# First raw-Bass version of the fused layernorm, ReLU and masked graph-attention kernel: five engine programs in nested hardware loops, with hand-written semaphores

A Trainium2 kernel in raw Bass, reviewed for correctness before it was run.

## The reference

~~~python
import numpy as np
import jax
import jax.numpy as jnp
def _softmax(x, axis=-1):
    return jax.nn.softmax(x, axis=axis)
def _gelu(x):
    return jax.nn.gelu(x, approximate=True)
def _silu(x):
    return jax.nn.silu(x)
def _sigmoid(x):
    return jax.nn.sigmoid(x)
def _layernorm(x, axis=-1, eps=1e-5):
    m = jnp.mean(x, axis=axis, keepdims=True)
    v = jnp.var(x, axis=axis, keepdims=True)
    return (x - m) / jnp.sqrt(v + eps)
def _scatter_add(tgt, idx, src, axis=0):
    return tgt.at[idx].add(src)
def _segment_sum(src, seg, n):
    return jax.ops.segment_sum(src, seg, n)
kernel_name = 'mk_adj_preln_d1_adj_256_915fe2'
def setup_inputs(seed: int = 0):
    np.random.seed(seed)
    _w = jnp.asarray
    def _rec_inputs():
        import jax
        import jax.numpy as jnp
        _gk = jax.random.key(seed)
        x = -0.0005207 + 1.001 * jax.random.normal(jax.random.fold_in(_gk, 1), (8192, 256), jnp.float32)
        _w = (1.0 + jnp.arange(8192, dtype=jnp.float32)) ** -0.5
        _w = _w / _w.mean()
        _pij = jnp.clip(0.00195312 * _w[:, None] * _w[None, :], 0.0, 1.0)
        _a = jax.random.uniform(jax.random.fold_in(_gk, 2), (8192, 8192)) < _pij
        adj = _a.astype(jnp.int32)
        return x, adj
    x, adj = _rec_inputs()
    def _L0_gnn_setup():
        import jax, jax.numpy as jnp
        import numpy as np
        N, D = (8192, 256)
        NEG_BIG = -9000000000000000.0
        key = jax.random.key(seed)
        k1, k2, k3 = jax.random.split(key, 3)
        h = jax.random.normal(k1, (N, D), dtype=jnp.float32)
        adj = jax.random.randint(k2, (N, N), 0, 2, dtype=jnp.int32)
        bound = np.sqrt(6.0 / (2 * D + 1)).astype(np.float32)
        a = jax.random.uniform(k3, (2 * D, 1), dtype=jnp.float32, minval=-bound, maxval=bound)
        return {'h': h, 'adj': adj, 'a': a}
    _L0_gnn_all = _L0_gnn_setup()
    _L0_gnn_in = {k: v for k, v in _L0_gnn_all.items() if k in ('a', )}
    del _L0_gnn_all
    return {
        "x": x,
        "adj": adj,
        "L0_gnn_a": _L0_gnn_in["a"],
    }
def reference(x, adj, L0_gnn_a):
    import jax
    import jax.numpy as jnp
    def _L0_gnn_ref(h, adj, a):
        import jax, jax.numpy as jnp
        import numpy as np
        N, D = (8192, 256)
        NEG_BIG = -9000000000000000.0
        d = h.shape[1]
        h1 = h @ a[:d]
        h2 = h @ a[d:]
        e = jax.nn.leaky_relu(h1 + h2.T, negative_slope=0.01)
        attention = jnp.where(adj > 0, e, NEG_BIG)
        attention = jax.nn.softmax(attention, axis=1)
        return attention @ h
    h = jnp.maximum(_layernorm(x, axis=-1), 0.0)
    x = x + _L0_gnn_ref(h, adj, L0_gnn_a)
    return x
_drawn_inputs = setup_inputs
def setup_inputs(seed=0):
    import zlib
    import numpy as np
    out = dict(_drawn_inputs(seed))
    spreads = {}
    factors = {}
    for name, (base, spread) in spreads.items():
        noise = np.random.default_rng([zlib.crc32(name.encode()), seed]).standard_normal(out[name].shape)
        drawn = base * np.exp(spread * noise) if base else spread * noise
        out[name] = jnp.asarray(drawn.astype(out[name].dtype))
    for name, factor in factors.items():
        out[name] = (out[name] * factor).astype(out[name].dtype)
    return out
~~~

## The kernel

A first version; none has passed the check yet.

The kernel computes x + softmax(mask(leaky_relu(h1 + h2ᵀ))) @ h in one pass, with h = relu(layernorm(x)) kept in SBUF as float32r high and low parts. The exponential is factored into per-row and per-column terms, so each weight is a max of a product and a floor, multiplied by the mask. Adjacency is converted to signed fp8 bytes, transposed four bytes per fp32 word on TensorE, and tested by sign on VectorE. Block 0 interleaves the normalisation prologue with attention; later blocks overlap evacuation, the denominators, the residual add and preparation of the next block's row factors.

~~~python
import concourse.bass as bass
from concourse import mybir
from contextlib import ExitStack
def masked_graph_attention(nc, x, adj, a, out):
    f32, f32r, i32, i8 = mybir.dt.float32, mybir.dt.float32r, mybir.dt.int32, mybir.dt.int8
    f8 = mybir.dt.float8e5
    ALU = mybir.AluOpType
    ACT = mybir.ActivationFunctionType
    ds = bass.ds
    P = 128
    N, D = x.shape
    G = 4
    BLK = P * G
    NB = N // BLK
    NI = NB // 2
    NT = N // P
    CI, PI = 2, 4
    CB, PB = CI * NI, PI * NI
    NTOT = NB * NI
    PAIR = 2 * BLK
    WC = D + 2
    HL, LL = 4, 2
    PS = 128
    EPS = 1e-5
    SLOPE = 0.01
    HEADROOM = 35.0
    x_v = x.rearrange("(c p e) d -> c p (e d)", p=P, e=G)
    out_v = out.rearrange("(c p e) d -> c p (e d)", p=P, e=G)
    adj_v = adj.rearrange("(b p t) j -> b p t j", p=P, t=G)
    a_row = a.rearrange("k o -> o k")
    ctx = ExitStack()
    with ctx:
        def sb(name, shape, dt):
            return ctx.enter_context(nc.sbuf_tensor(name, shape, dt))
        def pb(name, shape, dt):
            return ctx.enter_context(nc.psum_tensor(name, shape, dt))
        def sem(name):
            return ctx.enter_context(nc.semaphore(name))
        h_hi = sb("h_hi", [P, NT, WC], f32r)
        h_lo = sb("h_lo", [P, NT, WC], f32r)
        adj_in = sb("adj_in", [P, CI, G, BLK], i32)
        mask8 = sb("mask8", [P, CI, G, BLK], f8)
        mask_words = mask8[:, :, :, :].rearrange("p c t j -> p (c t j)").bitcast(f32).rearrange(
            "p (c t w) -> p c t w", c=CI, t=G)
        E = sb("E", [P, PAIR], f32)
        W = sb("W", [P, 2, PAIR], f32)
        w_hi = sb("w_hi", [P, HL, PAIR], f32r)
        w_lo = sb("w_lo", [P, LL, PAIR], f32r)
        r_rep = sb("r_rep", [P, 2, BLK], f32)
        rb = sb("rb", [P, G, P], f32)
        ident = sb("ident", [P, P], f32)
        ones = sb("ones", [P, P], f32)
        a_rep = sb("a_rep", [P, 2 * D], f32)
        xb = sb("xb", [P, G, D], f32)
        hb = sb("hb", [P, G, D], f32)
        hsum = hb[:, 0, :]
        stage = sb("stage", [P, G, WC], f32)
        hacc = stage[:, :, 0:D]
        r_all = sb("r_all", [P, NT], f32)
        q_all = sb("q_all", [P, NT], f32)
        bst = sb("bst", [P, G, 6], f32)
        mv = sb("mv", [P, G, 2], f32)
        rstd = sb("rstd", [P, G], f32)
        mhalf = sb("mhalf", [P, G], f32)
        h12 = sb("h12", [P, 2, G], f32)
        anorm = sb("anorm", [P, 2], f32)
        nshift = sb("nshift", [P, 2], f32)
        nsum = sb("nsum", [P, 1], f32)
        floor = sb("floor", [P, 1], f32)
        eps = sb("eps", [P, G], f32)
        d_now = sb("d_now", [P, G], f32)
        half = sb("half", [P, 2], f32)
        zrow = sb("zrow", [P, G], f32)
        den = sb("den", [P, G], f32)
        rinv = sb("rinv", [P, G], f32)
        acc = pb("acc", [P, G, 512], f32)
        T = pb("T", [P, CI, BLK], f32)
        T8 = T[:, :, :].rearrange("p c w -> p (c w)").bitcast(i8).rearrange("p (c i e) -> p c e i", c=CI, e=G)
        rep = pb("rep", [P, BLK], f32)
        hs_ps = pb("hs_ps", [P, 512], f32)
        junk = hs_ps[:, 0:D]
        s_a = sem("a_loaded")
        s_adj = [sem(f"adj_loaded{i}") for i in range(CI)]
        s_x = sem("x_loaded")
        s_const = sem("constants_ready")
        s_pool = sem("pool_step")
        s_mask = sem("mask_ready")
        s_T = sem("mask_transposed")
        s_e = sem("e_ready")
        s_w = sem("w_ready")
        s_hi = sem("hi_ready")
        s_lo = sem("lo_ready")
        s_lop = sem("lo_pool_ready")
        s_used = sem("pair_used")
        s_acc = sem("acc_done")
        s_free = sem("acc_evacuated")
        s_den = sem("den_step")
        s_rinv = sem("rinv_ready")
        s_fin = sem("finish_step")
        s_o = sem("out_ready")
        s_stored = sem("out_stored")
        s_rb = sem("rb_ready")
        s_rep = sem("rep_ready")
        s_rr = sem("r_rep_ready")
        s_bn = sem("bn_done")
        s_st = sem("stats_ready")
        s_rs = sem("rstd_ready")
        s_z = sem("normed")
        s_h = sem("h_ready")
        s_s = sem("scores_ready")
        s_ex = sem("exps_ready")
        s_hacc = sem("hacc_done")
        s_g = sem("scaled_ready")
        s_hh = sem("h_hi_ready")
        s_hl = sem("h_lo_ready")
        s_an = sem("a_squares")
        s_ns = sem("nshift_ready")
        s_fl = sem("floor_ready")
        s_hp = sem("hsum_psum_ready")
        s_hs = sem("hsum_ready")
        block = ctx.enter_context(nc.Block())
        def run(eng, iteration):
            def one(b, first_block, last_block):
                iteration(b, 0, first_block, last_block, True, False)
                with eng.Fori(1, NI - 1) as it:
                    iteration(b, it, first_block, last_block, False, False)
                iteration(b, NI - 1, first_block, last_block, False, True)
            one(0, True, False)
            with eng.Fori(1, NB - 1) as b:
                one(b, False, False)
            one(NB - 1, False, True)
        @block.sync
        def _(sp):
            def load_x(c):
                sp.dma_start(xb[:, :, :].rearrange("p e d -> p (e d)"), x_v[c]).then_inc(s_x, 16)
            def load_adj(b, it, kc, wait):
                n = b * NI + it
                if wait:
                    sp.wait_ge(s_mask, n * CI + kc - 1)
                sp.dma_start(adj_in[:, kc, :, :], adj_v[b, :, :, ds((it * CI + kc) * BLK, BLK)]).then_inc(
                    s_adj[kc], 16)
            def residual(b):
                if not isinstance(b, int) or b > 0:
                    sp.wait_ge(s_stored, 16 * b)
                else:
                    sp.wait_ge(s_z, NB)
                sp.dma_start(xb[:, :, :].rearrange("p e d -> p (e d)"), x_v[b]).then_inc(s_x, 16)
            def store(b):
                sp.wait_ge(s_o, b + 1)
                sp.dma_start(out_v[b], xb[:, :, :].rearrange("p e d -> p (e d)")).then_inc(s_stored, 16)
            def iteration(b, it, first_block, last_block, first, last):
                for kc in range(CI):
                    if first_block:
                        c = it * CI + kc
                        if not (first and kc == 0):
                            sp.wait_ge(s_z, c)
                        load_x(c)
                        if first and kc == 0:
                            sp.dma_start(a_rep[:, :], a_row.partition_broadcast(P)).then_inc(s_a, 16)
                    load_adj(b, it, kc, not (first_block and first))
                if first and not first_block:
                    residual(b - 1)
                if last and not first_block:
                    store(b - 1)
            run(sp, iteration)
            residual(NB - 1)
            store(NB - 1)
            sp.wait_ge(s_stored, 16 * NB)
        @block.gpsimd
        def _(pool):
            nc.gpsimd.memset(ident[:], 0.0).then_inc(s_pool, 1)
            nc.gpsimd.memset(ones[:], 1.0)
            nc.gpsimd.memset(mhalf[:], -0.5)
            nc.gpsimd.memset(half[:], 0.5)
            nc.gpsimd.memset(eps[:], EPS)
            nc.gpsimd.memset(hacc, 0.0)
            nc.gpsimd.memset(h_hi[:, :, D + 1:WC].bitcast(f32), 0.0)
            nc.gpsimd.memset(h_lo[:, :, D + 1:WC].bitcast(f32), 0.0)
            pool.wait_ge(s_pool, 1)
            nc.gpsimd.affine_select(out=ident[:], in_=ident[:], compare_op=ALU.not_equal, fill=1.0, base=0,
                                    pattern=[[-1, P]], channel_multiplier=1).then_inc(s_const, 1)
            pool.wait_ge(s_const, 1)
            pool.wait_ge(s_an, 1)
            nc.gpsimd.tensor_tensor(nshift[:], anorm[:], half[:], ALU.pow).then_inc(s_pool, 1)
            pool.wait_ge(s_pool, 2)
            nc.gpsimd.tensor_scalar(anorm[:], nshift[:], -(1.0 - SLOPE) * float(D) ** 0.5, HEADROOM,
                                    ALU.mult, ALU.add).then_inc(s_pool, 1)
            pool.wait_ge(s_pool, 3)
            nc.gpsimd.tensor_scalar(nshift[:], anorm[:], 0.0, None, ALU.min).then_inc(s_pool, 1)
            pool.wait_ge(s_pool, 4)
            nc.gpsimd.tensor_tensor(nsum[:], nshift[:, 0:1], nshift[:, 1:2], ALU.add).then_inc(s_ns, 1)
            def norm(c):
                pool.wait_ge(s_st, c + 1)
                if not isinstance(c, int) or c > 0:
                    pool.wait_ge(s_z, c)
                nc.gpsimd.tensor_tensor(rstd[:], mv[:, :, 1], eps[:], ALU.add).then_inc(s_pool, 1)
                pool.wait_ge(s_pool, 5 + c)
                nc.gpsimd.tensor_tensor(rstd[:], rstd[:], mhalf[:], ALU.pow).then_inc(s_rs, 1)
            def scale(c):
                pool.wait_ge(s_h, c + 1)
                nc.gpsimd.tensor_tensor(hacc, hacc, hb[:, :, :], ALU.add).then_inc(s_hacc, 1)
                pool.wait_ge(s_ex, c + 1)
                pool.wait_ge(s_hacc, c + 1)
                nc.gpsimd.tensor_tensor(hb[:, :, :], hb[:, :, :], d_now[:].unsqueeze(2).to_broadcast([P, G, D]),
                                        ALU.mult).then_inc(s_g, 1)
            def spread_r(b):
                if isinstance(b, int) and b == 0:
                    pool.wait_ge(s_ex, 1)
                else:
                    pool.wait_ge(s_rep, b)
                pool.wait_ge(s_const, 1)
                nc.gpsimd.tensor_copy(rb[:, :, :], r_all[:, ds(G * b, G)].unsqueeze(2).to_broadcast([P, G, P])
                                      ).then_inc(s_rb, 1)
            def subtract(g, k, early):
                pool.wait_ge(s_hi, g + 1)
                if not early:
                    pool.wait_ge(s_used, g + 1 - LL)
                nc.gpsimd.tensor_tensor(w_lo[:, k % LL, PAIR - PS:PAIR], W[:, k % 2, PAIR - PS:PAIR],
                                        w_hi[:, k % HL, PAIR - PS:PAIR].bitcast(f32), ALU.subtract).then_inc(s_lop, 1)
            def finish(b):
                pool.wait_ge(s_rinv, b + 1)
                pool.wait_ge(s_x, 16 * (NB + b + 1))
                if isinstance(b, int) and b == 0:
                    pool.wait_ge(s_hs, 1)
                for t in range(G):
                    u = stage[:, t, 0:D]
                    nc.gpsimd.tensor_tensor(hb[:, 1, :], hsum, zrow[:, t:t + 1].to_broadcast([P, D]), ALU.mult).then_inc(s_fin, 1)
                    pool.wait_ge(s_fin, 3 * (G * b + t) + 1)
                    nc.gpsimd.tensor_tensor(u, u, hb[:, 1, :], ALU.add).then_inc(s_fin, 1)
                    pool.wait_ge(s_fin, 3 * (G * b + t) + 2)
                    nc.gpsimd.tensor_tensor(hb[:, 2, :], u, rinv[:, t:t + 1].to_broadcast([P, D]), ALU.mult).then_inc(s_fin, 1)
                    pool.wait_ge(s_fin, 3 * (G * b + t) + 3)
                    last = nc.gpsimd.tensor_tensor(xb[:, t, :], xb[:, t, :], hb[:, 2, :], ALU.add)
                last.then_inc(s_o, 1)
            def iteration(b, it, first_block, last_block, first, last):
                n = b * NI + it
                if first and not last_block and first_block:
                    norm(0)
                    scale(0)
                    spread_r(0)
                    norm(1)
                    scale(1)
                for k in range(PI):
                    if first_block and not last:
                        c = it * CI + k // 2 + 2
                        if k % 2 == 0:
                            norm(c)
                        else:
                            scale(c)
                    subtract(n * PI + k, k, first_block and first and k < LL)
                if first and not first_block:
                    finish(b - 1)
                if last and not last_block:
                    spread_r(b + 1)
            run(pool, iteration)
            finish(NB - 1)
        @block.scalar
        def _(act):
            act.wait_ge(s_ns, 1)
            nc.scalar.activation(floor[:], nsum[:], ACT.Exp).then_inc(s_fl, 1)
            def relu(c):
                act.wait_ge(s_s, c + 1)
                hf = hb[:, :, :].rearrange("p e d -> p (e d)")
                nc.scalar.activation(hf, hf, ACT.Relu).then_inc(s_h, 1)
            def exps(c):
                k = ds(G * c, G)
                act.wait_ge(s_s, c + 1)
                nc.scalar.activation(r_all[:, k], h12[:, 0, :], ACT.Exp, bias=nshift[:, 0:1], scale=1.0 - SLOPE)
                nc.scalar.activation(q_all[:, k], h12[:, 1, :], ACT.Exp, bias=nshift[:, 1:2], scale=1.0 - SLOPE)
                nc.scalar.activation(d_now[:], h12[:, 1, :], ACT.Exp, scale=SLOPE).then_inc(s_ex, 1)
            def round_h(c):
                act.wait_ge(s_g, c + 1)
                act.wait_ge(s_ex, c + 1)
                nc.scalar.activation(h_hi[:, ds(G * c, G), 0:D], hb[:, :, :], ACT.Copy)
                nc.scalar.activation(h_hi[:, ds(G * c, G), D], d_now[:], ACT.Copy).then_inc(s_hh, 1)
            def convert(n, kc, wait):
                act.wait_ge(s_adj[kc], 16 * (n + 1))
                if wait:
                    act.wait_ge(s_T, n * CI + kc - 1)
                act.wait_ge(s_fl, 1)
                nc.scalar.activation(mask8[:, kc, :, :].rearrange("p t j -> p (t j)"),
                                     adj_in[:, kc, :, :].rearrange("p t j -> p (t j)"),
                                     ACT.Copy, bias=-0.5, scale=1.0, saturate=False).then_inc(s_mask, 1)
            def round_w(g, k, wait):
                act.wait_ge(s_w, g + 1)
                if wait:
                    act.wait_ge(s_used, g + 1 - HL)
                nc.scalar.activation(w_hi[:, k % HL, :], W[:, k % 2, :], ACT.Copy).then_inc(s_hi, 1)
            def copy_r(b):
                act.wait_ge(s_rep, b + 1)
                if not isinstance(b, int) or b > 1:
                    act.wait_ge(s_w, (b - 1) * PB)
                nc.scalar.activation(r_rep[:, b % 2, :], rep[:, :], ACT.Copy).then_inc(s_rr, 1)
            def evacuate(b):
                for t in range(G):
                    if t < G - 1:
                        act.wait_ge(s_acc, (G - 1) * b + t + 1)
                    else:
                        act.wait_ge(s_used, (b + 1) * PB)
                    if t == 0:
                        if isinstance(b, int) and b == 0:
                            act.wait_ge(s_hs, 1)
                        else:
                            act.wait_ge(s_o, b)
                    nc.scalar.activation(stage[:, t, :], acc[:, t, 0:WC], ACT.Copy).then_inc(s_free, 1)
            def iteration(b, it, first_block, last_block, first, last):
                n = b * NI + it
                if first_block and first:
                    for c in range(2):
                        exps(c)
                        relu(c)
                        if c == 0:
                            copy_r(0)
                        round_h(c)
                    convert(0, 0, False)
                for kc in range(CI):
                    if not (last_block and last and kc == 1):
                        convert(n + (kc + 1) // CI, (kc + 1) % CI, not (first_block and first and kc == 0))
                    for k in (2 * kc, 2 * kc + 1):
                        round_w(n * PI + k, k, not (first_block and first))
                        if first_block and not last:
                            c = it * CI + kc + 2
                            if k % 2 == 0:
                                exps(c)
                                relu(c)
                            else:
                                round_h(c)
                        if first and not first_block and k == 1:
                            evacuate(b - 1)
                if last and not last_block:
                    copy_r(b + 1)
                    if first_block:
                        act.wait_ge(s_hp, 1)
                        nc.scalar.activation(hsum, hs_ps[:, 0:D], ACT.Copy).then_inc(s_hs, 1)
            run(act, iteration)
            evacuate(NB - 1)
        @block.vector
        def _(dve):
            def stats(c):
                dve.wait_ge(s_x, 16 * (c + 1))
                if not isinstance(c, int) or c > 0:
                    dve.wait_ge(s_rs, c)
                for e in range(G):
                    last = nc.vector.bn_stats(bst[:, e, :], xb[:, e, :])
                last.then_inc(s_bn, 1)
                dve.wait_ge(s_bn, c + 1)
                for e in range(G):
                    last = nc.vector.bn_aggr(mv[:, e, :], bst[:, e, :])
                last.then_inc(s_st, 1)
            def normalise(c):
                dve.wait_ge(s_rs, c + 1)
                dve.wait_ge(s_st, c + 1)
                if not isinstance(c, int) or c > 0:
                    dve.wait_ge(s_hh, c)
                    dve.wait_ge(s_hl, c)
                    dve.wait_ge(s_ex, c)
                for e in range(G):
                    last = nc.vector.tensor_scalar(hb[:, e, :], xb[:, e, :], mv[:, e, 0:1], rstd[:, e:e + 1],
                                                   ALU.subtract, ALU.mult)
                last.then_inc(s_z, 1)
                dve.wait_ge(s_z, c + 1)
                for e in range(G):
                    for j in range(2):
                        last = nc.vector.scalar_tensor_tensor(junk, hb[:, e, :], 0.0, a_rep[:, j * D:(j + 1) * D],
                                                              ALU.max, ALU.mult, accum_out=h12[:, j, e:e + 1])
                last.then_inc(s_s, 1)
            def rest_h(c):
                dve.wait_ge(s_hh, c + 1)
                nc.vector.tensor_tensor(h_lo[:, ds(G * c, G), D], d_now[:],
                                        h_hi[:, ds(G * c, G), D].bitcast(f32), ALU.subtract)
                nc.vector.tensor_tensor(h_lo[:, ds(G * c, G), 0:D], hb[:, :, :],
                                        h_hi[:, ds(G * c, G), 0:D].bitcast(f32), ALU.subtract).then_inc(s_hl, 1)
            def factors(b, c, g, k):
                for u in range(2):
                    e = 2 * (k % 2) + u
                    last = nc.vector.tensor_scalar(E[:, u * BLK:(u + 1) * BLK], r_rep[:, b % 2, :],
                                                   q_all[:, ds(G * c + e, 1)], floor[:], ALU.mult, ALU.max)
                last.then_inc(s_e, 1)
            def weights(c_tot, g, k, wait):
                dve.wait_ge(s_T, c_tot + 1)
                dve.wait_ge(s_e, g + 1)
                if wait:
                    dve.wait_ge(s_lo, g - 1)
                    dve.wait_ge(s_lop, g - 1)
                kc = k // 2
                e0 = 2 * (k % 2)
                nc.vector.scalar_tensor_tensor(W[:, k % 2, :].rearrange("p (e i) -> p e i", e=2),
                                               T8[:, kc, e0:e0 + 2, :], 0.0,
                                               E[:, :].rearrange("p (e i) -> p e i", e=2),
                                               ALU.is_gt, ALU.mult).then_inc(s_w, 1)
            def subtract(g, k, early):
                dve.wait_ge(s_hi, g + 1)
                if not early:
                    dve.wait_ge(s_used, g + 1 - LL)
                nc.vector.tensor_tensor(w_lo[:, k % LL, 0:PAIR - PS], W[:, k % 2, 0:PAIR - PS],
                                        w_hi[:, k % HL, 0:PAIR - PS].bitcast(f32), ALU.subtract).then_inc(s_lo, 1)
            def denominators(b):
                dve.wait_ge(s_free, G * (b + 1))
                if not isinstance(b, int) or b > 0:
                    dve.wait_ge(s_o, b)
                nc.vector.tensor_scalar(zrow[:], stage[:, :, D], 0.0, None, ALU.is_equal).then_inc(s_den, 1)
                dve.wait_ge(s_den, 2 * b + 1)
                nc.vector.scalar_tensor_tensor(den[:], zrow[:], float(N), stage[:, :, D],
                                               ALU.mult, ALU.add).then_inc(s_den, 1)
                dve.wait_ge(s_den, 2 * b + 2)
                nc.vector.reciprocal(rinv[:], den[:]).then_inc(s_rinv, 1)
            dve.wait_ge(s_a, 16)
            for j in range(2):
                last = nc.vector.scalar_tensor_tensor(junk, a_rep[:, j * D:(j + 1) * D], 1.0,
                                                      a_rep[:, j * D:(j + 1) * D], ALU.mult, ALU.mult,
                                                      accum_out=anorm[:, j:j + 1])
            last.then_inc(s_an, 1)
            for c in range(2):
                stats(c)
                normalise(c)
                rest_h(c)
            dve.wait_ge(s_fl, 1)
            def iteration(b, it, first_block, last_block, first, last):
                n = b * NI + it
                if first:
                    dve.wait_ge(s_rr, b + 1)
                for k in range(PI):
                    kc = k // 2
                    g = n * PI + k
                    c = it * CI + kc
                    prologue = first_block and not last
                    if prologue and k % 2 == 0:
                        stats(c + 2)
                    factors(b, c, g, k)
                    if not (first_block and first and k < 2):
                        subtract(g - 2, (k + 2) % 4, first_block and first)
                    weights(n * CI + kc, g, k, not (first_block and first and k < 2))
                    if prologue and k % 2 == 0:
                        normalise(c + 2)
                    if prologue and k % 2 == 1:
                        rest_h(c + 2)
                if first and not first_block:
                    denominators(b - 1)
            run(dve, iteration)
            for k in range(2, 4):
                subtract(NTOT * PI - 4 + k, k, False)
            denominators(NB - 1)
        @block.tensor
        def _(pe):
            pe.wait_ge(s_const, 1)
            def transpose_mask(n, kc, wait):
                g = n * CI + kc
                pe.wait_ge(s_mask, g + 1)
                if wait:
                    pe.wait_ge(s_w, 2 * (g - 1))
                for t in range(G):
                    last = nc.tensor.transpose(T[:, kc, t * P:(t + 1) * P], mask_words[:, kc, t, :], ident[:])
                last.then_inc(s_T, 1)
            def lay_out_r(b):
                pe.wait_ge(s_rb, b + 1)
                if not isinstance(b, int) or b > 0:
                    pe.wait_ge(s_rr, b)
                for t in range(G):
                    last = nc.tensor.transpose(rep[:, t * P:(t + 1) * P], rb[:, t, :], ident[:])
                last.then_inc(s_rep, 1)
            def products(b, c, g, k, start, stop, fresh):
                pe.wait_ge(s_hi, g + 1)
                pe.wait_ge(s_lo, g + 1)
                pe.wait_ge(s_lop, g + 1)
                for t in range(G):
                    if start and not fresh:
                        pe.wait_ge(s_free, G * (b - 1) + t + 1)
                    for u in range(2):
                        tile = G * c + 2 * (k % 2) + u
                        cols = slice(u * BLK + t * P, u * BLK + (t + 1) * P)
                        rhs_hi = h_hi[:, ds(tile, 1), :].rearrange("p o w -> p (o w)")
                        rhs_lo = h_lo[:, ds(tile, 1), :].rearrange("p o w -> p (o w)")
                        nc.tensor.matmul(acc[:, t, 0:WC], w_hi[:, k % HL, cols], rhs_hi,
                                         start=start and u == 0, stop=False)
                        nc.tensor.matmul(acc[:, t, 0:WC], w_hi[:, k % HL, cols], rhs_lo, start=False, stop=False)
                        last = nc.tensor.matmul(acc[:, t, 0:WC], w_lo[:, k % LL, cols], rhs_hi,
                                                start=False, stop=stop and u == 1)
                    if stop and t < G - 1:
                        last.then_inc(s_acc, 1)
                last.then_inc(s_used, 1)
            def iteration(b, it, first_block, last_block, first, last):
                n = b * NI + it
                if first_block and first:
                    lay_out_r(0)
                    transpose_mask(0, 0, False)
                    transpose_mask(0, 1, False)
                if last and not last_block:
                    lay_out_r(b + 1)
                    if first_block:
                        pe.wait_ge(s_hacc, NB)
                        for e in range(G):
                            mm = nc.tensor.matmul(hs_ps[:, 0:D], ones[:], stage[:, e, 0:D],
                                                  start=(e == 0), stop=(e == G - 1))
                        mm.then_inc(s_hp, 1)
                for k in range(PI):
                    kc = k // 2
                    c = it * CI + kc
                    if first_block:
                        pe.wait_ge(s_hl, c + 1)
                    products(b, c, n * PI + k, k, first and k == 0, last and k == PI - 1, first_block)
                    if k % 2 == 0 and not (last_block and last):
                        transpose_mask(n + 1, kc, True)
            run(pe, iteration)
_INS = ['x', 'adj', 'L0_gnn_a']
def kernel(**inputs):
    import numpy as _np
    import concourse.bacc as _bacc
    from concourse import mybir as _mybir
    from concourse.bass_utils import run_bass_kernel_spmd as _run
    nc = _bacc.Bacc("TRN2", target_bir_lowering=False, num_devices=1)
    arrays, args = {}, []
    for name in _INS:
        v = _np.ascontiguousarray(inputs[name])
        arrays[f"in_{name}_dram"] = v
        args.append(nc.dram_tensor(f"in_{name}_dram", v.shape, _mybir.dt.from_np(v.dtype), kind="ExternalInput").ap())
    shape = inputs["x"].shape
    args.append(nc.dram_tensor("out_dram", shape, _mybir.dt.from_np(_np.dtype("float32")), kind="ExternalOutput").ap())
    masked_graph_attention(nc, *args)
    r = _run(nc, [arrays], core_ids=[0])
    return r.results[0]["out_dram"]
~~~

## The check

The check is the build for the chip, then a run in the instruction-level simulator with its race detector on. The run must end, and the outputs must be finite and agree with the reference within bounds. The ways it can end:

A. it passes
B. a data race: two accesses to the same memory (SBUF, PSUM or DRAM) that nothing orders, a PSUM bank conflict among them
C. a semaphore race: a wait that different increments can meet, or an increment or clear that is not ordered with a wait and can change what the wait sees
D. deadlock or hang: instructions wait on each other for ever, whether the build finds the cycle, the simulator stops, or the run times out
E. NaN or inf turns up in an output or on the way
F. wrong values: finite, but they differ from the reference by more than the check allows
G. a read of memory that was never written or still holds another tile's data, or an access out of bounds
H. the build refuses the kernel: no space, an operand or instruction that the hardware rules do not allow, or a check of the builder such as low-precision accumulation
I. the chip stops the program with an error

## The review, before the run

**Cross-engine order at a block's end (least trusted).** The row factors of block b+1 go from Pool `spread_r` to PE `lay_out_r` to ACT `copy_r`.

- PE runs `lay_out_r(b + 1)` at the top of the last iteration, before its `for k in range(PI)` loop of `products`. Its first wait is `pe.wait_ge(s_rb, b + 1)` with the argument b+1. For block 0 that means s_rb >= 2.
- The only increment of `s_rb` is in `spread_r`. Pool calls `spread_r(b + 1)` at the bottom of the same iteration, after all four `subtract` calls.
- Pool's `subtract` waits `pool.wait_ge(s_used, g + 1 - LL)` with LL = 2.

With numbers for b=0, it=7, n=7, the pairs are g = 28..31. PE finished g=27 in iteration 6, so `s_used` is 28.

- Pool `subtract(28)` needs 27 and `subtract(29)` needs 28, so both pass.
- `subtract(30)` needs 29, which only `products(28)` can supply.
- PE has not reached `products(28)`. It sits in `lay_out_r(1)` with `s_rb` = 1, the single increment from `spread_r(0)`.
- Pool cannot reach `spread_r(1)` until `subtract(30)` and `subtract(31)` pass.

This is a closed cycle: PE waits for Pool's `s_rb`, and Pool waits for PE's `s_used`. No other engine increments either semaphore. ACT then stops in `copy_r(1)` on `s_rep` and DVE stops on `s_rr` >= 2. SP stops once `s_mask` no longer advances. The `early` flag does not help, because it holds only in the first iteration.

**Rings elsewhere.**
- `adj_in` and `mask8`: reuse waits for chunk g-2 (`s_mask` >= g-1, `s_T` >= g-1). Safe.
- `T`: `s_w >= 2 * (g - 1)` covers both pairs of chunk g-2, and each chunk has its own bank. Safe.
- `W`: `s_lo` and `s_lop` >= g-1 cover pair g-2, and its ACT read is covered through `s_hi`. Safe.
- `w_hi` (4 slots) waits for `products(g-4)` and `w_lo` (2 slots) for `products(g-2)`. Safe.
- `acc`: each bank restarts only after its `s_free` count. Evacuation waits for `s_acc` or the block's last `s_used`. Safe.

**Waits skipped because `b - 1` is not an int in the loop.**
- `residual(0)` waits only for `s_stored` >= 0. It follows `load_adj(1,0,1)`, whose `s_mask` >= 16 implies ACT passed `exps(15)`, hence `s_z` = 16. Ordered.
- `finish(0)` skips `s_hs`, but `s_rinv` follows `s_free`, which follows the `hsum` copy on ACT. Ordered.

**Prologue.** `s_pool` reaches 4 before `norm(0)`, which matches `5 + c`. `xb`, `hb`, `h12`, `d_now`, `mv` and `rstd` are each released through `s_z`, `s_hh`, `s_hl`, `s_ex` or `s_rs`. Tracing iterations 0 and 1 by hand finds no cycle there.

**Space.** SBUF comes to about 212,000 bytes per partition, against the roughly 208 KiB the Trainium skill's SBUF page gives as usable; it fits narrowly. PSUM uses 4+2+1+1 = 8 banks.

**Layout.** Column 4w+e of a chunk and row 4p+t of a block match `x_v`, `adj_v`, `out_v` and `T8`. The bytes 0x38 and 0xB8 never form an fp32 NaN, infinity or subnormal word, and their int8 sign is the mask.

**Numerics.** The row factor cancels in the softmax. The `zrow` path gives the uniform mean for empty rows. The high/low split keeps three of the four partial products.

**Build doubts.** These are `pow` on Pool, float32r columns zeroed through an fp32 bitcast, runtime `b % 2` indexing, and `saturate=False`. None is evidently refused.

A: 4%, B: 5%, C: 2%, D: 76%, E: 1%, F: 3%, G: 1%, H: 7%, I: 1%.

Forecast: D.

## The result

The version failed with a data race.

~~~text
RaceCondition: Single-core race (core 0)
WRITE(hs_ps) without proper synchronization with prior op WRITE(hs_ps) which is DVE instruction #1, but this WRITE is only synchronized with DVE instructions through #0.
Prior Instruction I-1223 : DVE TensorScalarPtr wait:S[a_loaded]>=16 out=[dt.float32@hs_ps_set:[[512, 128], [1, 256]], dt.float32@anorm_set:[[2, 128], [1, 1]]] in=[dt.float32@a_rep_set:[[512, 128], [1, 256]], 1, dt.float32@a_rep_set:[[512, 128], [1, 256]]] op0=AluOpType.mult reverse0=False op1=AluOpType.mult reverse1=False apply_transpose=False is_tensor_scalar_addr=False is_scalar_tensor_tensor=True is_tensor_tensor_scan=False negate_second_output=False 
Current Instruction I-1224 : DVE TensorScalarPtr out=[dt.float32@hs_ps_set:[[512, 128], [1, 256]], dt.float32@anorm_set+1:[[2, 128], [1, 1]]] in=[dt.float32@a_rep_set+256:[[512, 128], [1, 256]], 1, dt.float32@a_rep_set+256:[[512, 128], [1, 256]]] op0=AluOpType.mult reverse0=False op1=AluOpType.mult reverse1=False apply_transpose=False is_tensor_scalar_addr=False is_scalar_tensor_tensor=True is_tensor_tensor_scan=False negate_second_output=False  update:S[a_squares]++1
~~~

## The repair

A later version passed the same check. Against the failing version:

~~~diff
--- before.py
+++ after.py
@@ -78,13 +78,14 @@
         T8 = T[:, :, :].rearrange("p c w -> p (c w)").bitcast(i8).rearrange("p (c i e) -> p c e i", c=CI, e=G)
         rep = pb("rep", [P, BLK], f32)
         hs_ps = pb("hs_ps", [P, 512], f32)
-        junk = hs_ps[:, 0:D]
+        junk = hs_ps[:, :].rearrange("p (u d) -> p u d", u=2)
         s_a = sem("a_loaded")
         s_adj = [sem(f"adj_loaded{i}") for i in range(CI)]
         s_x = sem("x_loaded")
         s_const = sem("constants_ready")
         s_pool = sem("pool_step")
         s_mask = sem("mask_ready")
+        s_gate = sem("convert_gate")
         s_T = sem("mask_transposed")
         s_e = sem("e_ready")
         s_w = sem("w_ready")
@@ -107,13 +108,12 @@
         s_rs = sem("rstd_ready")
         s_z = sem("normed")
         s_h = sem("h_ready")
-        s_s = sem("scores_ready")
+        s_dot = sem("row_sums_done")
         s_ex = sem("exps_ready")
         s_hacc = sem("hacc_done")
         s_g = sem("scaled_ready")
         s_hh = sem("h_hi_ready")
         s_hl = sem("h_lo_ready")
-        s_an = sem("a_squares")
         s_ns = sem("nshift_ready")
         s_fl = sem("floor_ready")
         s_hp = sem("hsum_psum_ready")
@@ -180,7 +180,7 @@
             nc.gpsimd.affine_select(out=ident[:], in_=ident[:], compare_op=ALU.not_equal, fill=1.0, base=0,
                                     pattern=[[-1, P]], channel_multiplier=1).then_inc(s_const, 1)
             pool.wait_ge(s_const, 1)
-            pool.wait_ge(s_an, 1)
+            pool.wait_ge(s_dot, 2)
             nc.gpsimd.tensor_tensor(nshift[:], anorm[:], half[:], ALU.pow).then_inc(s_pool, 1)
             pool.wait_ge(s_pool, 2)
             nc.gpsimd.tensor_scalar(anorm[:], nshift[:], -(1.0 - SLOPE) * float(D) ** 0.5, HEADROOM,
@@ -240,6 +240,8 @@
                     spread_r(0)
                     norm(1)
                     scale(1)
+                if last and not last_block:
+                    spread_r(b + 1)
                 for k in range(PI):
                     if first_block and not last:
                         c = it * CI + k // 2 + 2
@@ -250,8 +252,6 @@
                     subtract(n * PI + k, k, first_block and first and k < LL)
                 if first and not first_block:
                     finish(b - 1)
-                if last and not last_block:
-                    spread_r(b + 1)
             run(pool, iteration)
             finish(NB - 1)
         @block.scalar
@@ -259,12 +259,12 @@
             act.wait_ge(s_ns, 1)
             nc.scalar.activation(floor[:], nsum[:], ACT.Exp).then_inc(s_fl, 1)
             def relu(c):
-                act.wait_ge(s_s, c + 1)
+                act.wait_ge(s_dot, 2 * G * (c + 1) + 2)
                 hf = hb[:, :, :].rearrange("p e d -> p (e d)")
                 nc.scalar.activation(hf, hf, ACT.Relu).then_inc(s_h, 1)
             def exps(c):
                 k = ds(G * c, G)
-                act.wait_ge(s_s, c + 1)
+                act.wait_ge(s_dot, 2 * G * (c + 1) + 2)
                 nc.scalar.activation(r_all[:, k], h12[:, 0, :], ACT.Exp, bias=nshift[:, 0:1], scale=1.0 - SLOPE)
                 nc.scalar.activation(q_all[:, k], h12[:, 1, :], ACT.Exp, bias=nshift[:, 1:2], scale=1.0 - SLOPE)
                 nc.scalar.activation(d_now[:], h12[:, 1, :], ACT.Exp, scale=SLOPE).then_inc(s_ex, 1)
@@ -277,7 +277,7 @@
                 act.wait_ge(s_adj[kc], 16 * (n + 1))
                 if wait:
                     act.wait_ge(s_T, n * CI + kc - 1)
-                act.wait_ge(s_fl, 1)
+                act.sem_inc(s_gate, 1)
                 nc.scalar.activation(mask8[:, kc, :, :].rearrange("p t j -> p (t j)"),
                                      adj_in[:, kc, :, :].rearrange("p t j -> p (t j)"),
                                      ACT.Copy, bias=-0.5, scale=1.0, saturate=False).then_inc(s_mask, 1)
@@ -361,9 +361,10 @@
                 dve.wait_ge(s_z, c + 1)
                 for e in range(G):
                     for j in range(2):
-                        last = nc.vector.scalar_tensor_tensor(junk, hb[:, e, :], 0.0, a_rep[:, j * D:(j + 1) * D],
-                                                              ALU.max, ALU.mult, accum_out=h12[:, j, e:e + 1])
-                last.then_inc(s_s, 1)
+                        dve.wait_ge(s_dot, 2 * G * c + 2 * e + j + 1)
+                        nc.vector.scalar_tensor_tensor(junk[:, j, :], hb[:, e, :], 0.0, a_rep[:, j * D:(j + 1) * D],
+                                                       ALU.max, ALU.mult, accum_out=h12[:, j, e:e + 1]
+                                                       ).then_inc(s_dot, 1)
             def rest_h(c):
                 dve.wait_ge(s_hh, c + 1)
                 nc.vector.tensor_tensor(h_lo[:, ds(G * c, G), D], d_now[:],
@@ -371,6 +372,8 @@
                 nc.vector.tensor_tensor(h_lo[:, ds(G * c, G), 0:D], hb[:, :, :],
                                         h_hi[:, ds(G * c, G), 0:D].bitcast(f32), ALU.subtract).then_inc(s_hl, 1)
             def factors(b, c, g, k):
+                if not isinstance(g, int) or g > 0:
+                    dve.wait_ge(s_w, g)
                 for u in range(2):
                     e = 2 * (k % 2) + u
                     last = nc.vector.tensor_scalar(E[:, u * BLK:(u + 1) * BLK], r_rep[:, b % 2, :],
@@ -406,10 +409,9 @@
                 nc.vector.reciprocal(rinv[:], den[:]).then_inc(s_rinv, 1)
             dve.wait_ge(s_a, 16)
             for j in range(2):
-                last = nc.vector.scalar_tensor_tensor(junk, a_rep[:, j * D:(j + 1) * D], 1.0,
-                                                      a_rep[:, j * D:(j + 1) * D], ALU.mult, ALU.mult,
-                                                      accum_out=anorm[:, j:j + 1])
-            last.then_inc(s_an, 1)
+                nc.vector.scalar_tensor_tensor(junk[:, j, :], a_rep[:, j * D:(j + 1) * D], 1.0,
+                                               a_rep[:, j * D:(j + 1) * D], ALU.mult, ALU.mult,
+                                               accum_out=anorm[:, j:j + 1]).then_inc(s_dot, 1)
             for c in range(2):
                 stats(c)
                 normalise(c)
~~~

## Which parts matter

Each of these was run through the same check:

- only the part of the repair at lines 81 to 88 (from `junk = hs_ps[:, 0:D]`) of the failing version: was refused by the build ("AssertionError: scalar_tensor_tensor free size mismatch: AP[0] has 512 elements per partition, AP[1] has 256 elements per partition /   line 519, in kernel: masked_graph_attention(nc, *args) /   line 338, in masked_graph_attention: @block.vector")

## Why

**The fault.** `junk = hs_ps[:, 0:D]` is one 256-column scratch area in PSUM. It takes the elementwise result that VectorE's `scalar_tensor_tensor` must write while only `accum_out` is wanted. The first VectorE loop issues two such instructions:

- j = 0 writes `junk` and `anorm[:, 0:1]`.
- j = 1 writes the same `junk` and `anorm[:, 1:2]`.

Only `last.then_inc(s_an, 1)` increments a semaphore, so the j = 0 instruction signals nothing, and no wait stands between the two.

The message matches this. I-1223 waits for `a_loaded`, reads `a_rep` from offset 0 and has no update field. I-1224 reads `a_rep_set+256`, writes `anorm_set+1` and updates `a_squares`. Both name `hs_ps` with 256 elements. The detector does not count program order on VectorE as ordering, so it reports a write after a write: prior instruction #1, synchronised only through #0.

The same pattern is in `normalise`. Eight writes to `junk` follow each other per chunk, and only the last increments `s_s`. That makes 7 unordered neighbouring pairs in each of 16 chunks, besides the reported one. Between chunks the order holds: `normalise(c)` waits for `s_ex` >= c, and ACT's `exps(c-1)` had waited for `s_s` >= c.

**What removes it.** `junk` becomes two halves of the bank, so the two `anorm` writes no longer overlap. In `normalise`, each write goes to `junk[:, j, :]`, increments `s_dot`, and first waits for `2 * G * c + 2 * e + j + 1`. The write (c, e, j) is number 2Gc + 2e + j + 3 on `s_dot`. Its wait is therefore for the write two before it, the last user of that half.

Pool's `s_dot` >= 2 and ACT's `2 * G * (c + 1) + 2` replace `s_an` and `s_s` with the same meaning. This is a real order, not a silenced check. The bytes it protects, however, are never read as results.

**The run of a part.** The part with the new `junk` view and the declaration of `s_gate` was refused by the build, because the instructions still passed the whole view: 512 elements against 256. It shows that the view needs the `junk[:, j, :]` uses. It says nothing more about the race.

**Lines with no part in this race.**

- `spread_r(b + 1)` moves to before Pool's pair loop. In the failing code, PE's last iteration calls `lay_out_r(b + 1)` before its `products`, while Pool called `spread_r(b + 1)` after its `subtract` calls. In block 0, PE waits for `s_rb` >= 2, which only Pool's later `spread_r(1)` gives. Pool's earlier `subtract(30)` waits for `s_used` >= 29, which only PE's later `products(28)` gives. By reading, that is a deadlock, later in the run than the race (not run).
- `dve.wait_ge(s_w, g)` in `factors` orders the overwrite of `E` after `weights(g-1)` read it, another VectorE pair that had no wait in most trips. Whether the detector would have reported it is not run.
- `act.sem_inc(s_gate, 1)` replaces a wait for `s_fl`. No line printed waits for `s_gate`, and the evidence does not settle what it is for.

Neither the deadlock nor the `E` pair was reported by a run shown. No run shows the `junk` and `s_dot` lines together without the other changes.

## On a chip

Probably only the checker objects to the reported pair: nothing reads `junk`, the sums go to separate columns of `anorm` and `h12`, and PE writes `hs_ps` only after `s_hacc` reaches 16, which lies behind all the `junk` writes. This rests on the code. The Trainium skill's VectorE page measures stale reads after writes without a semaphore on the same engine, but nothing shown measures two such writes to a discarded area.

## The review in hindsight

The review chose D and gave B 5 per cent. Its deadlock argument holds by reading, and the repair moves the very `spread_r(b + 1)` call it pointed at. The check failed earlier, at the first two VectorE instructions of the `anorm` loop, whereas the deadlock sits in the last iteration of block 0.

The step that went wrong is the buffer inventory. "Rings elsewhere" goes through `adj_in`, `mask8`, `T`, `W`, `w_hi`, `w_lo` and `acc`. The prologue paragraph says `xb`, `hb`, `h12`, `d_now`, `mv` and `rstd` "are each released". Neither names `junk` or `E`, and `hs_ps` appears only as one of 8 banks. The overwrites that VectorE makes of these two by itself were thus left unchecked.

The code showed otherwise before any run. VectorE waits for its own increments elsewhere, as in `dve.wait_ge(s_bn, c + 1)`, `dve.wait_ge(s_z, c + 1)` and `dve.wait_ge(s_e, g + 1)`. The two `junk` loops have one fixed destination, no wait inside, and an increment on the last instruction only. The review did trace iterations 0 and 1 for cycles, but it did not look there for a race on these two buffers, which would stop the run before the deadlock.

## What to carry to other kernels

In raw code with hand-written semaphores, list every output of every instruction, the thrown-away ones included, and, TensorE's matmuls apart, treat two overlapping writes by one engine as unordered until a wait or an explicit drain shows otherwise. A loop whose trips share a destination and signal only on the last instruction is the shape to look for; the repair gave the trips two slots and made each reuse of a slot wait for the increment of the last write to it. When two faults are found or suspected, place both on the run's time line, because the check may stop at the earlier one, as it did here.
